# Last edge group handled on its 32 real partitions only, and the ring wrap-around folded into a helper shared by the two output paths

A Trainium2 kernel in Tile, reviewed for correctness before it was run.

## The reference

~~~python
import numpy as np
import jax
import jax.numpy as jnp
def _softmax(x, axis=-1):
    return jax.nn.softmax(x, axis=axis)
def _gelu(x):
    return jax.nn.gelu(x, approximate=True)
def _silu(x):
    return jax.nn.silu(x)
def _sigmoid(x):
    return jax.nn.sigmoid(x)
def _layernorm(x, axis=-1, eps=1e-05):
    m = jnp.mean(x, axis=axis, keepdims=True)
    v = jnp.var(x, axis=axis, keepdims=True)
    return (x - m) / jnp.sqrt(v + eps)
def _scatter_add(tgt, idx, src, axis=0):
    return tgt.at[idx].add(src)
def _segment_sum(src, seg, n):
    return jax.ops.segment_sum(src, seg, n)
kernel_name = 'mk_gnn_resnorm_d1_gnn_r8_658456'
def setup_inputs(seed: int=0):
    np.random.seed(seed)
    _w = jnp.asarray
    def _rec_inputs():
        import jax
        import jax.numpy as jnp
        _gk = jax.random.key(seed)
        x = -0.0005121 + 1.001 * jax.random.normal(jax.random.fold_in(_gk, 1), (12500, 64), jnp.float32)
        src = jax.random.randint(jax.random.fold_in(_gk, 2), (400000,), 0, 12500, jnp.int32)
        dst = jnp.minimum((12500 * jax.random.uniform(jax.random.fold_in(_gk, 3), (400000,)) ** 2.0).astype(jnp.int32), 99999)
        _o = jnp.argsort(dst, stable=True)
        src = src[_o]
        dst = dst[_o]
        edge_attr_64 = -9.77346e-05 + 0.999888 * jax.random.normal(jax.random.fold_in(_gk, 12), (400000, 64), jnp.float32)
        return (x, src, dst, edge_attr_64)
    x, src, dst, edge_attr_64 = _rec_inputs()
    def _L0_gnn_setup():
        import jax, jax.numpy as jnp
        import numpy as np
        N_NODES = 6250
        N_EDGES = 100000
        NDIM_IN = 64
        EDIM = 64
        NDIM_OUT = 64
        key = jax.random.key(seed)
        ks = jax.random.split(key, 8)
        def xav(k, shape):
            fan_in, fan_out = (shape[0], shape[-1])
            std = np.sqrt(2.0) * np.sqrt(2.0 / (fan_in + fan_out))
            return jax.random.normal(k, shape, dtype=jnp.float32) * std
        return {'nfeats': jax.random.normal(ks[0], (N_NODES, NDIM_IN), dtype=jnp.float32), 'efeats': jax.random.normal(ks[1], (N_EDGES, EDIM), dtype=jnp.float32), 'W_ne': xav(ks[2], (NDIM_IN + EDIM, NDIM_OUT)), 'W_attn': xav(ks[3], (2 * NDIM_IN + EDIM, 1)), 'b_attn': jnp.zeros((1,), dtype=jnp.float32), 'W_out': xav(ks[4], (NDIM_IN + NDIM_OUT, NDIM_OUT)), 'src': jax.random.randint(ks[5], (N_EDGES,), 0, N_NODES, dtype=jnp.int64 if jax.config.jax_enable_x64 else jnp.int32), 'dst': jax.random.randint(ks[6], (N_EDGES,), 0, N_NODES, dtype=jnp.int64 if jax.config.jax_enable_x64 else jnp.int32)}
    _L0_gnn_all = _L0_gnn_setup()
    _L0_gnn_in = {k: v for k, v in _L0_gnn_all.items() if k in ('W_ne', 'W_attn', 'b_attn', 'W_out')}
    del _L0_gnn_all
    return {'x': x, 'src': src, 'dst': dst, 'edge_attr_64': edge_attr_64, 'L0_gnn_W_ne': _L0_gnn_in['W_ne'], 'L0_gnn_W_attn': _L0_gnn_in['W_attn'], 'L0_gnn_b_attn': _L0_gnn_in['b_attn'], 'L0_gnn_W_out': _L0_gnn_in['W_out']}
def reference(x, src, dst, edge_attr_64, L0_gnn_W_ne, L0_gnn_W_attn, L0_gnn_b_attn, L0_gnn_W_out):
    import jax
    import jax.numpy as jnp
    def _L0_gnn_ref(nfeats, efeats, W_ne, W_attn, b_attn, W_out, src, dst):
        import jax, jax.numpy as jnp
        import numpy as np
        N_NODES = 6250
        N_EDGES = 100000
        NDIM_IN = 64
        EDIM = 64
        NDIM_OUT = 64
        N = nfeats.shape[0]
        h_src = nfeats[src]
        h_dst = nfeats[dst]
        z_att = jnp.concatenate([h_src, h_dst, efeats], axis=-1)
        e = jax.nn.leaky_relu(z_att @ W_attn + b_attn, negative_slope=0.01)[:, 0]
        m = jnp.concatenate([h_src, efeats], axis=-1) @ W_ne
        emax = jax.ops.segment_max(e, dst, num_segments=N)
        ex = jnp.exp(e - emax[dst])
        denom = jax.ops.segment_sum(ex, dst, num_segments=N)
        alpha = ex / denom[dst]
        z = jax.ops.segment_sum(alpha[:, None] * m, dst, num_segments=N)
        out = jax.nn.relu(jnp.concatenate([nfeats, z], axis=-1) @ W_out)
        return out
    x = _layernorm(x + _L0_gnn_ref(x, edge_attr_64, L0_gnn_W_ne, L0_gnn_W_attn, L0_gnn_b_attn, L0_gnn_W_out, src, dst), axis=-1)
    return x
_drawn_inputs = setup_inputs
def setup_inputs(seed=0):
    import zlib
    import numpy as np
    out = dict(_drawn_inputs(seed))
    spreads = {}
    factors = {}
    for name, (base, spread) in spreads.items():
        noise = np.random.default_rng([zlib.crc32(name.encode()), seed]).standard_normal(out[name].shape)
        drawn = base * np.exp(spread * noise) if base else spread * noise
        out[name] = jnp.asarray(drawn.astype(out[name].dtype))
    for name, factor in factors.items():
        out[name] = (out[name] * factor).astype(out[name].dtype)
    return out
~~~

## The kernel before

This version read memory that it had not written, or went out of bounds:

~~~text
RuntimeError: Attempt to read data for sbuf tensor zx_24088 (id: 2589) accessed memory that's potentially conflicting with
  - zx_23242 (line 162, id: 2484)
~~~

Parts that the change does not touch are left out, as marked.

~~~python
from contextlib import ExitStack, nullcontext
import concourse.bass as bass
import concourse.tile as tile
from concourse import mybir
from concourse.bass import ds
from concourse.masks import make_identity
from concourse._compat import with_exitstack
F32 = mybir.dt.float32
I32 = mybir.dt.int32
AF = mybir.ActivationFunctionType
OP = mybir.AluOpType
AX = mybir.AxisListType
P = 128
T = 4
GE = P * T
U = 16
LOOK = 4
SLOPE = 0.01
EPS = 1e-5
FAR = 2.0 ** 112
FLOOR = -1e31
S = 48
BG = 32
SG = 4
BS = 16
HQ = 4
EW = 65
ZB = 8
HB = 5
RING = 3072
NBC = 4
LATE = 8.0
NOW = 2
BF16 = mybir.dt.bfloat16
EngineType = mybir.EngineType
def sorted_path(ctx, tc, x, dst, idx, edge, w_ne, w_attn, b_attn, w_out, out, flag):
    nc = tc.nc
    N, D = x.shape
    E = edge.shape[0]
    NB = (N + P - 1) // P
    NFULL = N // P
    TAIL = N - NFULL * P
    NG = idx.shape[0]
    REST = E - (NG - 1) * GE
    RP = REST // T
    assert REST == P and NG % BG
    within = "a destination is a node"
    const = ctx.enter_context(tc.tile_pool(name="const", bufs=1))
    dram = ctx.enter_context(tc.tile_pool(name="dram", bufs=1, space=bass.MemoryType.DRAM))
    ident = const.tile([P, P], F32, name="ident")
    make_identity(nc, ident)
    ones_row = const.tile([1, P], F32, name="ones_row")
    nc.vector.memset(ones_row, 1.0)
    ones_col = const.tile([P, 1], F32, name="ones_col")
    nc.vector.memset(ones_col, 1.0)
    ENDS = ((3, 3, 3, 3), (3, 3, 3, 3), (2, 2, 1, 1))
# ... lines 57 to 66 left out
    eps_col = const.tile([P, 1], F32, name="eps_col")
    nc.vector.memset(eps_col, EPS)
    d3s = [const.tile([P, P + 2], I32, name=f"edges_of{i}") for i in range(2)]
    mrows = [const.tile([1, 2, P + 2], F32, name=f"tops{i}") for i in range(2)]
    srows = [const.tile([1, 2, P + 2], F32, name=f"dens{i}") for i in range(2)]
# ... lines 72 to 75 left out
    b_col = const.tile([P, 1], F32, name="b_col")
    wne = const.tile([P, D], F32, name="wne")
    wout = const.tile([D, 2, D], F32, name="wout")
    slots0 = const.tile([P, S], F32, name="slots0")
    nc.gpsimd.iota(slots0, pattern=[[1, S]], base=0, channel_multiplier=0,
                   allow_small_or_imprecise_dtypes=True)
    acc = const.tile([P, RING + S], F32, name="acc")
    xall = const.tile([P, NB, EW], F32, name="xall")
    table = dram.tile([NB * P, EW], F32, name="table")
    SD = (NB * P + 2 * S - 1) // S * S
    sdflat = dram.tile([SD], F32, name="sdflat")
    wins = [dram.tile([P, S], F32, name=f"wins{k}") for k in range((NG + P - 1) // P)]
    d0i = const.tile([1, NG], I32, name="d0i")
    lates = const.tile([P, len(sizes)], F32, name="lates")
    d0b = const.tile([P, NG], F32, name="d0b")
    fars = const.tile([P, len(sizes)], F32, name="fars")
    ups = const.tile([P, len(sizes)], F32, name="ups")
    earlies = const.tile([P, len(sizes)], F32, name="earlies")
    both = const.tile([P, D], F32, name="both")
    scrap_row = const.tile([1, 1], F32, name="scrap_row")
    loop = ExitStack()
    chunks = loop.enter_context(tc.tile_pool(name="chunks", bufs=2))
    feats = loop.enter_context(tc.tile_pool(name="feats", bufs=ZB))
    tiny = loop.enter_context(tc.tile_pool(name="tiny", bufs=2))
    psum = loop.enter_context(tc.tile_pool(name="psum", bufs=2, space=bass.MemoryType.PSUM))
# ... lines 101 to 107 left out
    fixed = psum.tile([P, 512], F32, name="fixed", bufs=1)
# ... lines 109 to 114 left out
    soft = psum.tile([P, 512], F32, name="soft", bufs=1)
    yraw, ev, scan1, scan2 = cut(soft, T * BG, P, P, P)
    yraw = yraw.rearrange("p (t g) -> p t g", t=T)
    lines = psum.tile([P, 512], F32, name="lines", bufs=1)
    ends, ini, farp, w_src = cut(lines, 2 * P, 4, P + 1, D)
    ends = ends[0:1].rearrange("o (k i) -> o k i", k=2)
    pps = psum.tile([P, 512], F32, name="pps", bufs=1)
# ... lines 122 to 124 left out
    def listed(k):
        g0, G = starts[k], sizes[k]
        srcs = chunks.tile([P, BS, 2 * T], I32, name="srcs", bufs=3)
        last = g0 + G == NG
        if last:
            nc.vector.memset(srcs, 0)
            nc.sync.dma_start(out=srcs[0:RP, G - 1], in_=idx[NG - 1, P - RP:P])
        for a in range(0, G - last, SG if k == 0 else G):
            b = min(a + (SG if k == 0 else G), G - last)
            nc.sync.dma_start(out=srcs[:, a:b], in_=idx[g0 + a:g0 + b].rearrange("g p c -> p g c"))
        return srcs
    def as_floats(k, srcs):
        G = sizes[k]
        nc.scalar.activation(pp[:, :, 0:G], srcs[:, 0:G, T:2 * T].rearrange("p g t -> p t g"), AF.Copy)
    def slots_of(k):
        g0, G = starts[k], sizes[k]
        drel = chunks.tile([P, T, BG], F32, name="drel", bufs=3)
        nc.vector.tensor_tensor(drel[:, :, 0:G], pp[:, :, 0:G],
                                d0b[:, g0:g0 + G].unsqueeze(1).to_broadcast([P, T, G]), op=OP.subtract)
        if g0 + G == NG:
            nc.vector.memset(drel[RP:2 * RP, :, G - 1:G], -1.0)
            nc.vector.memset(drel[2 * RP:P, :, G - 1:G], -1.0)
        nc.vector.tensor_reduce(fars[:, k:k + 1], drel[:, :, 0:G], axis=AX.XY, op=OP.max)
        nc.vector.tensor_scalar(fars[:, k:k + 1], fars[:, k:k + 1], 1.0 - widths[k], None, op0=OP.add)
        return drel
    def edges(g0, n):
        ze = feats.tile([P, SG, T, D], F32, name="ze", bufs=3)
        whole = min(n, NG - 1 - g0)
        if whole:
            nc.sync.dma_start(out=ze[:, 0:whole].rearrange("p g t f -> p g (t f)"),
                              in_=edge[g0 * GE:(g0 + whole) * GE, :].rearrange("(g p t) f -> p g (t f)", g=whole, t=T))
        if whole < n:
            nc.vector.memset(ze[:, n - 1], 0.0)
            nc.sync.dma_start(out=ze[0:RP, n - 1],
                              in_=edge[E - REST:E, :].rearrange("(p t) f -> p t f", t=T))
        return ze
    def gather(g0, n, srcs, b0, plain):
        zx = feats.tile([P, SG, T, EW + D], F32, name="zx")
        for g in range(n):
            for t in range(T):
                r = RP if g0 + g == NG - 1 else P
                at = srcs[0:r, g0 + g - b0, t:t + 1]
                nc.gpsimd.indirect_dma_start(
                    out=zx[0:r, g, t, 1:EW] if plain else zx[0:r, g, t, 0:EW], out_offset=None,
                    in_=x[:, :] if plain else table[:, :],
                    in_offset=bass.IndirectOffsetOnAxis(ap=at, axis=0))
        return zx
    fetched, early = {}, {}
    def ahead_of(g0, n, b0):
        Sk = widths[starts.index(b0)]
        ze = early.pop(g0) if g0 in early else edges(g0, n)
        wrow = tiny.tile([P, SG, S], F32, name="wrow")[:, :, 0:Sk]
        for k in range(g0 // P, (g0 + n - 1) // P + 1):
            a, b1 = max(g0, k * P), min(g0 + n, (k + 1) * P)
            by = nc.sync if b0 else nc.scalar
            by.dma_start(out=wrow[:, a - g0:b1 - g0, :],
                              in_=wins[k][a - k * P:b1 - k * P, 0:Sk].unsqueeze(0).to_broadcast([P, b1 - a, Sk]))
        fetched[g0] = ze, wrow
    def scores(g0, n, zx, drel, b0, plain):
        b = g0 - b0
        Sk = widths[starts.index(b0)]
        ze, wrow = fetched.pop(g0)
        nc.scalar.activation(win[:, 0:n, 0:Sk], wrow[:, 0:n, :], AF.Copy)
        nc.scalar.activation(zx[:, 0:n, :, EW:EW + D], ze[:, 0:n], AF.Copy)
        pr = feats.tile([P, SG, T, D], F32, name="pr", bufs=1)
        nc.vector.tensor_tensor(pr[:, 0:n], ze[:, 0:n],
                                w_edge.unsqueeze(1).to_broadcast([P, n, T, D]), op=OP.mult)
        nc.vector.tensor_reduce(ysum[:, 0:n], pr[:, 0:n], axis=AX.X, op=OP.add)
        if plain:
            nc.vector.tensor_tensor(pr[:, 0:n], zx[:, 0:n, :, 1:EW],
                                    w_src.unsqueeze(1).unsqueeze(1).to_broadcast([P, n, T, D]), op=OP.mult)
            nc.vector.tensor_reduce(zx[:, 0:n, :, 0], pr[:, 0:n], axis=AX.X, op=OP.add)
        nc.vector.tensor_tensor(ysum[:, 0:n], ysum[:, 0:n], zx[:, 0:n, :, 0], op=OP.add)
        hot = work.tile([P, SG, T, S], BF16, name="hot", bufs=HB)[:, :, :, 0:Sk]
        nc.vector.tensor_tensor(
            hot[:, 0:n], slots[:, 0:Sk].unsqueeze(1).unsqueeze(1).to_broadcast([P, n, T, Sk]),
            drel[:, :, b:b + n].rearrange("p t g -> p g t").unsqueeze(3).to_broadcast([P, n, T, Sk]),
            op=OP.is_equal)
        at = pr[:, :, :, 0:Sk]
        nc.vector.tensor_tensor(at[:, 0:n], hot[:, 0:n],
                                win[:, 0:n, 0:Sk].unsqueeze(2).to_broadcast([P, n, T, Sk]), op=OP.mult)
        sdst = tiny.tile([P, SG, T], F32, name="sdst")
        nc.vector.tensor_reduce(sdst[:, 0:n], at[:, 0:n], axis=AX.X, op=OP.add)
        nc.vector.tensor_tensor(yraw[:, :, b:b + n].rearrange("p t g -> p g t"), ysum[:, 0:n], sdst[:, 0:n], op=OP.add)
        return hot
    def in_order(row):
        return row.rearrange("o (g h) -> o h g", h=HQ)
    def to_line(line, col):
        nc.tensor.transpose(in_order(line), col, ident)
    def to_col(col, line):
        nc.tensor.transpose(col, line, ident[0:1, 0:1])
    def turned(table_):
        line = tiny.tile([1, 2, P], F32, name="line")
        nc.scalar.activation(line.rearrange("o k (h g) -> o k h g", h=HQ),
                             table_[:, :, 0:P].rearrange("o k (g h) -> o k h g", h=HQ), AF.Copy)
        for i in range(2):
            to_col(ini[:, i:i + 1], line[:, i, :])
    def neighbours(k):
        g0, G = starts[k], sizes[k]
        d3 = d3s[k % 2]
        last = g0 + G == NG
        if k and G < BS:
            nc.vector.memset(d3, N)
        n = G - 1 if last else G
        for h in range(HQ):
            r0 = 0
            if g0 == 0 and h == 0:
                nc.vector.memset(d3[0:1, 0:1], -1)
                nc.sync.dma_start(out=d3[0:1, 1:P + 2], in_=dst[0:P + 1].unsqueeze(0))
                r0 = 1
            if n > r0:
                at = dst[(g0 + r0) * GE + h * P - 1:(g0 + r0) * GE + h * P]
                nc.sync.dma_start(out=d3[h * BG + r0:h * BG + n, :],
                                  in_=bass.AP(at.tensor, at.offset, [[GE, n - r0], [1, P + 2]]))
        if last:
            nc.sync.dma_start(out=d3[n:n + 1, 0:P + 1], in_=dst[E - P - 1:E].unsqueeze(0))
    def between(k):
        d3 = d3s[k % 2]
        far = rows.tile([P, P + 2], F32, name="far")
        nc.scalar.activation(far, d3, AF.Copy, scale=FAR)
        nc.scalar.activation(farp, d3[:, 0:P + 1], AF.Copy, scale=FAR)
        nfar = tiny.tile([P, 1], F32, name="nfar")
        nc.scalar.activation(nfar, d3[:, P + 1:P + 2], AF.Copy, scale=-FAR)
        step = rows.tile([P, P + 1], F32, name="step", bufs=2)
        nc.vector.tensor_tensor_reduce(step, farp, far[:, 1:P + 2], 1.0, -3e38, OP.subtract, OP.max, ups[:, k:k + 1])
        same = rows.tile([P, P + 1], F32, name="same", bufs=2)
        nc.scalar.activation(same, step, AF.Relu, bias=1.0)
        pen = rows.tile([P, 2, P], F32, name="pen", bufs=2)
        nc.scalar.activation(pen[:, 0, :], far[:, 1:P + 1], AF.Identity, bias=far[:, 0:1], scale=-1.0)
        nc.scalar.activation(pen[:, 1, :], far[:, 1:P + 1], AF.Identity, bias=nfar)
        mask = rows.tile([P, 2, P], F32, name="mask", bufs=2)
# ... lines 256 to 260 left out
    def lines_of(step, same, pen, mask):
        rw = tiny.tile([1, 4, P], F32, name="rw")
# ... lines 263 to 265 left out
    def softmax(k, about, carry, fill):
        G = sizes[k]
        first = k == 0
        R = HQ * G
# ... lines 270 to 280 left out
        er = rows.tile([P, T, P // T], F32, name="turned")
# ... lines 282 to 287 left out
        bnd = rows.tile([P, 2], F32, name="bnd")
# ... lines 289 to 298 left out
        tops = rows.tile([P, P], F32, name="level")
        nc.vector.scalar_tensor_tensor(tops, pen[:, 1, :], ini[:, 1:2], scan1, op0=OP.add, op1=OP.max)
        dl = rows.tile([P, P], F32, name="turned")
        nc.vector.tensor_tensor(dl, ev, tops, op=OP.subtract)
        nc.scalar.activation(ev, dl, AF.Exp)
        if not first:
            over = tiny.tile([1, 2], F32, name="over")
            nc.vector.tensor_scalar(over[:, 0:1], rtm[:, 0:1], top[:, 0:1], 0.0, op0=OP.subtract, op1=OP.max)
            nc.scalar.activation(over[:, 1:2], over[:, 0:1], AF.Exp, scale=-1.0)
            nc.scalar.activation(den[:, 0:1], carry[1], AF.Copy, scale=over[:, 1:2])
        nc.vector.tensor_tensor_scan(scan1, same[:, 0:P], ev, 0.0, OP.mult, OP.add)
        nc.vector.tensor_tensor_scan(scan2[:, ::-1], same[:, 1:P + 1][:, ::-1], scan1[:, ::-1], 0.0, OP.mult, OP.max)
        bnd = rows.tile([P, 2], F32, name="bnd")
        nc.scalar.activation(bnd, scan2[:, 0:P:P - 1], AF.Copy)
        to_line(ends[:, 0, :], bnd[:, 1:2])
        to_line(ends[:, 1, :], bnd[:, 0:1])
        fill()
        nc.vector.tensor_tensor_scan(rts[:, 0:R][:, ::-1], rw[:, 3, 0:R][:, ::-1], ends[:, 1, 0:R][:, ::-1],
                                     0.0, OP.mult, OP.add)
        nc.vector.tensor_tensor_scan(den[:, 1:P + 1], rw[:, 2, :], ends[:, 0, :], den[:, 0:1] if not first else 0.0, OP.mult, OP.add)
        turned(srow)
        fill()
        nc.vector.scalar_tensor_tensor(scan1, mask[:, 1, :], ini[:, 1:2], scan2, op0=OP.mult, op1=OP.add)
        nc.vector.scalar_tensor_tensor(scan2, mask[:, 0, :], ini[:, 0:1], scan1, op0=OP.mult, op1=OP.add)
        share = rows.tile([P, P], F32, name="level")
        nc.vector.reciprocal(share, scan2)
        al = rows.tile([P, T, P // T], F32, name="turned")
# ... lines 326 to 329 left out
        if not first:
            both_ = scrap[0:1, 0:1]
            nc.vector.tensor_scalar(both_, rts[:, 0:1], den[:, 0:1], None, op0=OP.add)
            part = tiny.tile([1, 1], F32, name="part")
            nc.vector.reciprocal(part, both_)
            keep = tiny.tile([1, 1], F32, name="keep")
            nc.scalar.activation(keep, part, AF.Copy, scale=den[:, 0:1])
            to_col(ini[:, 2:3], keep.to_broadcast([1, P]))
            fac = ini[:, 2:3]
        return fac, (top[:, R:R + 1], den[:, R:R + 1])
    def weights(g0, n, hot, b0):
        b = g0 - b0
        Sk = widths[starts.index(b0)]
        w = work.tile([P, SG, T, S], F32, name="w", bufs=4)[:, :, :, 0:Sk]
        nc.vector.tensor_tensor(
            w[:, 0:n], hot[:, 0:n],
            alpha[:, :, b:b + n].rearrange("p t g -> p g t").unsqueeze(3).to_broadcast([P, n, T, Sk]),
            op=OP.mult)
        return w
    def bank(k):
        return psum.tile([P, SG, P], F32, name="pg", bufs=4)[:, :, 0:widths[k]]
    def products(k, pg, zx, w, groups):
        for g in groups:
            for t in range(T):
                if k + 2 < len(sizes):
                    nc.tensor.matmul(pg[:, g, :], zx[:, g, t, 1:EW + D], w[:, g, t, :],
                                     start=(t == 0), stop=(t == T - 1))
                else:
                    for at in (0, D):
                        nc.tensor.matmul(pg[at:at + D, g, :], zx[:, g, t, 1 + at:1 + at + D], w[:, g, t, :],
                                         start=(t == 0), stop=(t == T - 1))
    def add_in(g0, n, pg, b0, fac):
        Sk = widths[starts.index(b0)]
        _, vs = nc.values_load_multi_w_load_instructions(
            d0i[0:1, g0:g0 + n], engines=(EngineType.DVE,), min_val=0, max_val=RING - 1,
            skip_runtime_bounds_check_because=within)
        for g in range(n):
            if g == 0 and fac is not None:
                a1 = acc[:, ds(vs[0], 1)]
                nc.vector.tensor_scalar(a1, a1, fac, None, op0=OP.mult)
            ag = acc[:, ds(vs[g], Sk)]
            nc.vector.tensor_tensor(ag, ag, pg[:, g, :], op=OP.add)
    CB = 7
    before = ExitStack()
    pre = before.enter_context(tc.tile_pool(name="pre", bufs=2))
    attn = pre.tile([P, 3 * D], F32, name="attn", bufs=1)
    nc.scalar.dma_start(out=attn, in_=w_attn.rearrange("k o -> o k").to_broadcast([P, 3 * D]))
    nc.scalar.dma_start(out=b_col, in_=b_attn.unsqueeze(0).to_broadcast([P, 1]))
    nc.scalar.dma_start(out=wne, in_=w_ne)
    nc.scalar.dma_start(out=wout, in_=w_out.rearrange("(h k) o -> k h o", h=2))
    lists = {0: listed(0)}
    xts = []
    for c0 in range(0, NB, CB):
# ... lines 383 to 385 left out
        if c1 > NFULL:
            nc.vector.memset(xt[:, NFULL - c0:NB - c0, :], 0.0)
            nc.sync.dma_start(out=xt[0:TAIL, NFULL - c0, 1:EW], in_=x[NFULL * P:N, :])
        if f1 > c0:
            nc.sync.dma_start(
                out=xt[:, 0:f1 - c0, 1:EW],
                in_=x[c0 * P:f1 * P, :].rearrange("(b p) f -> p b f", p=P))
        xts.append(xt)
    nc.sync.dma_start(out=d0i, in_=dst.rearrange("(o n) -> o n", o=1)[:, 0:E:GE])
    lists[1] = listed(1)
    sd = const.tile([P, NB], F32, name="sd")
    NW = len(wins)
    d0p = const.tile([P, NW], I32, name="d0p")
    wks = [const.tile([P, S], F32, name=f"wk{k}") for k in range(NW)]
    nc.scalar.activation(w_dst, attn[:, D:2 * D], AF.Copy)
    nc.scalar.activation(w_src, attn[:, 0:D], AF.Copy)
    nc.scalar.activation(fixed[:, 0:S], slots0, AF.Copy)
    nc.scalar.activation(fixed[:, S:S + D], attn[:, 2 * D:3 * D], AF.Copy)
    nc.vector.memset(yraw, 0.0)
    with before:
# ... lines 406 to 409 left out
        def dots(c0, c1, by, to):
            prod = pre.tile([P, 2 * CB, D], F32, name="prod")
# ... lines 412 to 416 left out
        zero = pre.tile([1, SD - NB * P], F32, name="zero", bufs=1)
# ... lines 418 to 422 left out
        with tc.manual_schedule(engines={EngineType.DVE, EngineType.Pool, EngineType.Activation, EngineType.PE, EngineType.SP}):
# ... lines 424 to 428 left out
            psd = psum.tile([P, SG, P], F32, name="pg", bufs=4)[0:NB, 0, :]
            nc.tensor.transpose(psd, sd, ident)
            sdt = pre.tile([NB, P], F32, name="sdt", bufs=1)
# ... lines 432 to 442 left out
            d0f = pre.tile([1, NG], F32, name="d0f", bufs=1)
            nc.vector.tensor_copy(d0f, d0i)
            for g0 in range(0, NG, 3 * P):
                n = min(3 * P, NG - g0)
                pb = psum.tile([P, SG, P], F32, name="pg", bufs=4).rearrange("p k n -> p (k n)")
                nc.tensor.matmul(pb[:, :n], ones_row, d0f[:, g0:g0 + n], start=True, stop=True)
                nc.scalar.activation(d0b[:, g0:g0 + n], pb[:, :n], AF.Copy)
            turns_ = pre.tile([1, NG], F32, name="turns_", bufs=1)
# ... lines 451 to 458 left out
    work = loop.enter_context(tc.tile_pool(name="work", bufs=2))
    rows = loop.enter_context(tc.tile_pool(name="rows", bufs=1))
    with tc.issue_after(last_of_front):
        nc.vector.memset(acc, 0.0)
    pwt = psum.tile([P, SG, P], F32, name="pg", bufs=4)
    nc.tensor.transpose(pwt[0:D, 0, :], wne, ident)
    wt = work.tile([D, NBC, P], F32, name="xtt", bufs=3)
    nc.vector.tensor_copy(wt[:, 0, :], pwt[0:D, 0, :])
    nc.tensor.matmul(pwt[:, 1, 0:D], wt[:, 0, :], wout[:, 1, :], start=True, stop=True)
    nc.vector.tensor_copy(both, pwt[:, 1, 0:D])
    def late_of(k):
        nc.vector.tensor_scalar(lates[:, k:k + 1], d0b[:, starts[k] + sizes[k] - 1:starts[k] + sizes[k]],
                                float(S - RING - cleaned[-1] * P), None, op0=OP.add)
    def raised():
        worst = tiny.tile([P, 4], F32, name="worst")
        bad = tiny.tile([P, 4], F32, name="bad")
        for i, (col, op) in enumerate(((fars, OP.max), (ups, OP.max), (lates, OP.max), (earlies, OP.min))):
            nc.vector.tensor_reduce(worst[:, i:i + 1], col, axis=AX.X, op=op)
        nc.vector.tensor_scalar(bad[:, 0:3], worst[:, 0:3], 0.0, None, op0=OP.is_gt)
        nc.vector.tensor_scalar(bad[:, 3:4], worst[:, 3:4], 0.0, None, op0=OP.is_lt)
        pbad = psum.tile([P, SG, P], F32, name="pg", bufs=4)[0:1, 0, 0:4]
        nc.tensor.matmul(pbad, ones_col, bad, start=True, stop=True)
        some = tiny.tile([1, 1], F32, name="some")
        nc.vector.tensor_reduce(some, pbad, axis=AX.X, op=OP.max)
        nc.vector.tensor_scalar(some, some, 1.0, None, op0=OP.min)
        nc.vector.tensor_copy(flag, some)
    def finish0(c0):
        pxt = psum.tile([P, NBC, P], F32, name="pg", bufs=4)
        for j in range(min(NBC, NB - c0)):
            nc.tensor.transpose(pxt[0:D, j, :], xall[:, c0 + j, 1:EW], ident)
        return c0, pxt
    def finish1(c0, pxt):
        n = min(NBC, NB - c0)
        xtt = work.tile([D, NBC, P], F32, name="xtt", bufs=3)
        nc.scalar.activation(xtt[:, 0:n, :], pxt[0:D, 0:n, :], AF.Copy)
        return c0, xtt
    def front(c0, xtt, po):
        for j in range(min(NBC, NB - c0)):
            nc.tensor.matmul(po[:, j, :], xtt[:, j, :], wout[:, 0, :], start=True, stop=True)
        return c0, po
    def behind_front(c0, po):
        a0 = c0 * P % RING
        for j in range(min(NBC, NB - c0)):
            nc.tensor.matmul(po[:, j, :], acc[:, a0 + j * P:a0 + (j + 1) * P], both, start=False, stop=True,
                             skip_group_check=True)
        return c0, po
    def finish2(c0, xtt):
        n = min(NBC, NB - c0)
        a0 = c0 * P % RING
        if a0 == 0 and c0:
            nc.vector.tensor_tensor(acc[:, 0:S], acc[:, 0:S], acc[:, RING:RING + S], op=OP.add)
            nc.vector.memset(acc[:, RING:RING + S], 0.0)
        po = psum.tile([P, NBC, P], F32, name="pg", bufs=4)[:, 0:n, 0:D]
        for j in range(n):
            nc.tensor.matmul(po[:, j, :], xtt[:, j, :], wout[:, 0, :], start=True, stop=False)
            nc.tensor.matmul(po[:, j, :], acc[:, a0 + j * P:a0 + (j + 1) * P], both, start=False, stop=True)
        cleaned.append(c0 + n)
        return c0, po
    def finish3(c0, po, more=True):
        n = min(NBC, NB - c0)
        nf = min(n, NFULL - c0)
        a0 = c0 * P % RING
        if c0 * P + RING < N:
            nc.vector.memset(acc[:, a0:a0 + n * P], 0.0)
        nc.vector.scalar_tensor_tensor(po, po, 0.0, xall[:, c0:c0 + n, 1:EW], op0=OP.max, op1=OP.add)
        mean = tiny.tile([P, NBC], F32, name="mean")[:, 0:n]
        nc.vector.tensor_reduce(mean, po, axis=AX.X, op=OP.add)
        nc.vector.scalar_tensor_tensor(po, mean.unsqueeze(2).to_broadcast([P, n, D]), -1.0 / D, po, op0=OP.mult, op1=OP.add)
        sq = work.tile([P, NBC, D], F32, name="sq", bufs=2)
        nc.scalar.activation(sq[:, 0:n, :], po, AF.Square)
        var = tiny.tile([P, NBC], F32, name="var")[:, 0:n]
        nc.vector.tensor_reduce(var, sq[:, 0:n, :], axis=AX.X, op=OP.add)
        nc.scalar.activation(var, var, AF.Sqrt, scale=1.0 / D, bias=eps_col)
        if more:
            nc.scalar.activation(scrap_row[:, 0:1], ones_row[:, 0:1], AF.Exp)
        nc.vector.reciprocal(var, var)
        yo = work.tile([P, NBC, D], F32, name="yo", bufs=2)
        nc.vector.tensor_tensor(yo[:, 0:n, :], po, var.unsqueeze(2).to_broadcast([P, n, D]), op=OP.mult)
        if nf:
            nc.sync.dma_start(out=out[c0 * P:(c0 + nf) * P, :].rearrange("(b p) f -> p b f", p=P),
# ... lines 539 to 544 left out
    for c0 in range(0, NB, NBC):
        share = min(1.0, (c0 + NBC) * P / N) ** 0.5
        need = E * share + LATE * (E * share * (1.0 - share)) ** 0.5 + GE / 4
        while k + 1 < len(sizes) and starts[k + 1] * GE < need:
            k += 1
        due[k].append(c0)
    nc.vector.memset(earlies, 0.0)
    with loop:
# ... lines 553 to 582 left out
        with tc.manual_schedule(engines={EngineType.PE, EngineType.DVE, EngineType.Activation, EngineType.SP}):
# ... lines 584 to 592 left out
            for k, G in enumerate(sizes):
# ... lines 594 to 604 left out
                for i, (g0, n) in enumerate(lots[k]):
                    if g0 in follows:
                        ahead_of(*follows[g0])
                    if k == 0 and i == len(lots[k]) - 1:
                        for j in range(1, NW):
                            m = min(P, NG - j * P)
                            nc.sync.dma_start(out=wins[j][0:m, :], in_=wks[j][0:m])
                    hot = scores(g0, n, tiles[i], drel, b0, k == 0)
                    parts.append((g0, n, tiles[i], hot))
                    if i == 0:
                        about = lines_of(*about)
                        if turned_x:
                            ready_x, turned_x = finish1(*turned_x), None
                        if due[k] and not final:
                            nc.vector.tensor_scalar(earlies[:, k:k + 1], d0b[:, starts[k + 1]:starts[k + 1] + 1],
                                                    -float((due[k][-1] + NBC) * P), None, op0=OP.add)
                    if i == (0 if final else 1):
                        if more:
                            as_floats(k + 2, lists[k + 2])
                        if k + 1 < len(sizes):
                            after = between(k + 1)
                        if open_:
                            finish3(*open_)
                            open_ = None
                    if final and i == 1:
                        late_of(k)
                        raised()
                        fronts = [front(*ready_x, pps[:, T * BS:T * BS + NBC * D].rearrange("p (j d) -> p j d", d=D))]
                        c0 = ready_x[0] + NBC
                        assert NB - NBC // 2 <= c0 < NB
                        x1 = finish1(*finish0(c0))
                        fronts.append(front(*x1, pps[:, T * BS + 2 * P + D:512].rearrange("p (j d) -> p j d", d=D)))
# ... lines 637 to 639 left out
                if final:
                    nc.scalar.activation(scrap_row[:, 0:1], ones_row[:, 0:1], AF.Sqrt)
                    lasts = [(g0, n, zx, weights(g0, n, hot, b0)) for g0, n, zx, hot in parts]
                sums.extend(behind)
                behind.clear()
                if final:
                    for i, (g0, n, zx, w) in enumerate(lasts):
                        pg = bank(k)
                        products(k, pg, zx, w, range(n))
                        sums.append((g0, n, pg, b0, fac if i == 0 else None))
                    break
                add_up()
                if after:
                    about = after
                    at_ends(*about)
                if done and ready_x:
                    assert done.pop(0) == ready_x[0]
                    open_, ready_x = finish2(*ready_x), None
                if not ready_x and cleaned[-1] < NB:
                    turned_x = finish0(cleaned[-1])
                late_of(k)
                for i, (g0, n, zx, hot) in enumerate(parts):
                    w = weights(g0, n, hot, b0)
                    if i < NOW:
                        pg = bank(k)
                        products(k, pg, zx, w, range(n))
                        sums.append((g0, n, pg, b0, fac if i == 0 else None))
                    else:
                        later.append([k, g0, n, zx, w, b0, 0, None])
                if more:
                    ready[k + 2] = slots_of(k + 2)
            add_up()
            assert done == [c0 for c0, _ in fronts] and open_ is None
            for part in fronts:
                behind_front(*part)
        for part in fronts:
            finish3(*part, more=False)
def general_path(ctx, tc, x, dst, idx, edge, w_ne, w_attn, b_attn, w_out, out):
    nc = tc.nc
    N, D = x.shape
    E = edge.shape[0]
    NB = (N + P - 1) // P
    NFULL = N // P
    TAIL = N - NFULL * P
    NG = idx.shape[0]
    NSLOT = U + LOOK
    RW = D + 2
    AW = D + RW
    const = ctx.enter_context(tc.tile_pool(name="const", bufs=1))
    dram = ctx.enter_context(tc.tile_pool(name="dram", bufs=1, space=bass.MemoryType.DRAM))
    ident = const.tile([P, P], F32, name="ident")
    make_identity(nc, ident)
    attn = const.tile([P, 3 * D], F32, name="attn")
    nc.sync.dma_start(out=attn, in_=w_attn.rearrange("k o -> o k").to_broadcast([P, 3 * D]))
    b_col = const.tile([P, 1], F32, name="b_col")
    nc.sync.dma_start(out=b_col, in_=b_attn.unsqueeze(0).to_broadcast([P, 1]))
    wne = const.tile([P, D], F32, name="wne")
    nc.scalar.dma_start(out=wne[0:D, :], in_=w_ne[D:2 * D, :])
    nc.scalar.dma_start(out=wne[D:2 * D, :], in_=w_ne[0:D, :])
    wout = const.tile([D, 2, D], F32, name="wout")
    nc.scalar.dma_start(out=wout, in_=w_out.rearrange("(h k) o -> k h o", h=2))
    w_edge = attn[:, 2 * D:3 * D].unsqueeze(1)
    part = const.tile([P, 1], F32, name="part")
    nc.gpsimd.iota(part, pattern=[[0, 1]], base=0, channel_multiplier=1,
                   allow_small_or_imprecise_dtypes=True)
    blkbase = const.tile([P, NB + 1], F32, name="blkbase")
    nc.gpsimd.iota(blkbase, pattern=[[P, NB + 1]], base=0, channel_multiplier=0,
                   allow_small_or_imprecise_dtypes=True)
    negslot = const.tile([P, 1], F32, name="negslot")
    nc.vector.tensor_scalar(negslot, part, -FAR, None, op0=OP.mult)
    blk_col = const.tile([P, 1], F32, name="blk_col")
    nc.vector.tensor_scalar(blk_col, part, -float(NB), None, op0=OP.add)
    acc = const.tile([P, NB + 1, AW], F32, name="acc")
    nc.gpsimd.memset(acc, 0.0)
    st = const.tile([P, NB + 1, 3], F32, name="st")
    nc.vector.memset(st[:, :, 0:2], 0.0)
    nc.vector.memset(st[:, :, 2:3], FLOOR)
    table = dram.tile([NB * P, RW], F32, name="table")
    xt = const.tile([P, NB, RW], F32, name="xt")
    nc.vector.memset(xt[:, NFULL:NB, :], 0.0)
    nc.vector.memset(xt[:, :, D + 1:D + 2], 1.0)
    CB = 14
    with tc.tile_pool(name="pre", bufs=2) as pre:
        for c0 in range(0, NB, CB):
# ... lines 724 to 732 left out
            for k, to in ((0, xt[:, c0:c1, D]), (1, st[:, c0:c1, 0])):
                prod = pre.tile([P, CB, D], F32, name="prod")
# ... lines 735 to 743 left out
    first_k = const.tile([P, 1], F32, name="first_k")
    end_k = const.tile([P, 1], F32, name="end_k")
    off_col = const.tile([P, 1], F32, name="off_col")
    total = const.tile([1, 1], I32, name="total")
    NJ = (NG + P - 1) // P
    NGF = E // GE
    with tc.tile_pool(name="rng", bufs=1) as rng, \
            tc.tile_pool(name="rngp", bufs=1, space=bass.MemoryType.PSUM) as rngp:
        dg = rng.tile([P, NJ, GE], I32, name="dg")
        gmin = rng.tile([P, NJ], F32, name="gmin")
        gmax = rng.tile([P, NJ], F32, name="gmax")
# ... lines 755 to 769 left out
        pmin = rngp.tile([P, NJ, P], F32, name="pmin")
        pmax = rngp.tile([P, NJ, P], F32, name="pmax")
# ... lines 772 to 774 left out
        lo = rng.tile([P, 1], F32, name="lo")
        hi = rng.tile([P, 1], F32, name="hi")
        nc.vector.tensor_scalar(lo, part, float(P), None, op0=OP.mult)
        nc.vector.tensor_scalar(hi, part, float(P), float(P - 1), op0=OP.mult, op1=OP.add)
        gno = rng.tile([P, NJ, P], F32, name="gno")
        nc.gpsimd.iota(gno, pattern=[[P, NJ], [1, P]], base=1, channel_multiplier=0,
                       allow_small_or_imprecise_dtypes=True)
        met = rng.tile([P, NJ, P], F32, name="met")
        mark = rng.tile([P, NJ, P], F32, name="mark")
        nc.vector.tensor_scalar(met, pmin, hi, None, op0=OP.is_le)
        nc.vector.scalar_tensor_tensor(met, pmax, lo, met, op0=OP.is_ge, op1=OP.mult)
        last = rng.tile([P, 1], F32, name="last")
        nfirst = rng.tile([P, 1], F32, name="nfirst")
        first = rng.tile([P, 1], F32, name="first")
        cnt = rng.tile([P, 1], F32, name="cnt")
# ... lines 790 to 797 left out
        ones = rng.tile([P, P], F32, name="ones")
        nc.gpsimd.memset(ones, 1.0)
        upto = rng.tile([P, P], F32, name="upto")
        nc.gpsimd.affine_select(out=upto, in_=ones, pattern=[[1, P]], compare_op=OP.is_ge,
                                fill=0.0, base=0, channel_multiplier=-1)
        pend = rngp.tile([P, 1], F32, name="pend")
# ... lines 804 to 807 left out
        ptot = rngp.tile([1, 1], F32, name="ptot")
        nc.tensor.matmul(ptot, ones[:, 0:1], cnt, start=True, stop=True)
        nc.vector.tensor_copy(total, ptot)
    kk = const.tile([P, NSLOT], F32, name="kk")
    nc.gpsimd.iota(kk, pattern=[[1, NSLOT]], base=0, channel_multiplier=0,
                   allow_small_or_imprecise_dtypes=True)
    ent = const.tile([1, NSLOT, 4], I32, name="ent")
    ent_next = const.tile([1, NSLOT, 4], I32, name="ent_next")
    nc.vector.memset(ent_next, 0)
    ring_idx = [const.tile([P, 2 * T], I32, name=f"ring_idx{u}") for u in range(U)]
    ring = [const.tile([P, T, AW], F32, name=f"ring{u}") for u in range(U)]
    work = ctx.enter_context(tc.tile_pool(name="work", bufs=2))
    tiny = ctx.enter_context(tc.tile_pool(name="tiny", bufs=4))
    def entries(psum, to):
        hit = tiny.tile([P, NSLOT], F32, name="hit")
        nc.vector.tensor_scalar(hit, kk, end_k, None, op0=OP.is_lt)
        nc.vector.scalar_tensor_tensor(hit, kk, first_k, hit, op0=OP.is_ge, op1=OP.mult)
        pe = psum.tile([1, 2, 64], F32, name="pe", bufs=1)
        nc.tensor.matmul(pe[:, 0, 0:NSLOT], off_col, hit, start=True, stop=True)
        nc.tensor.matmul(pe[:, 1, 0:NSLOT], blk_col, hit, start=True, stop=True)
        grp = tiny.tile([1, NSLOT], F32, name="grp")
# ... lines 829 to 846 left out
    def scores(psum, i):
# ... lines 848 to 850 left out
        dcol = tiny.tile([P, T], F32, name="dcol")
        nc.vector.tensor_scalar(dcol, xi[:, T:2 * T], blkbase[:, ds(b, 1)], None, op0=OP.subtract)
        pd = psum.tile([P, T, P], F32, name="pd")
        for t in range(T):
            nc.tensor.transpose(pd[:, t, :], dcol[:, t:t + 1].to_broadcast([P, P]), ident)
        pen = work.tile([P, T, P], F32, name="pen")
        nc.scalar.activation(pen, pd, AF.Abs, bias=negslot, scale=FAR)
        prod = work.tile([P, T, D], F32, name="prod")
        nc.vector.tensor_tensor(prod, z[:, :, 0:D], w_edge.to_broadcast([P, T, D]), op=OP.mult)
        s = tiny.tile([P, T], F32, name="s")
        nc.vector.tensor_reduce(s, prod, axis=AX.X, op=OP.add)
        nc.vector.tensor_tensor(s, s, z[:, :, 2 * D], op=OP.add)
        psc = psum.tile([P, T, P], F32, name="psc")
# ... lines 864 to 866 left out
    def maxima(b, pd, pen, psc):
        m = work.tile([P, T, P], F32, name="m")
        gm = tiny.tile([P, 1], F32, name="gm")
# ... lines 870 to 873 left out
        y = tiny.tile([P, 1], F32, name="y")
        nc.vector.tensor_tensor(y, gm, sb[:, 0:1], op=OP.add)
        top = tiny.tile([P, 1], F32, name="top")
        nc.vector.scalar_tensor_tensor(top, y, SLOPE, y, op0=OP.mult, op1=OP.max)
        nc.vector.tensor_tensor(top, top, sb[:, 2:3], op=OP.max)
        bias = tiny.tile([P, 3], F32, name="bias")
# ... lines 880 to 882 left out
        low = work.tile([P, T, P], F32, name="low")
        nc.scalar.activation(low, m, AF.Exp, bias=bias[:, 1:2], scale=SLOPE)
        corr = tiny.tile([P, 1], F32, name="corr")
        nc.scalar.activation(corr, bias[:, 2:3], AF.Exp)
        return low, corr
    def weights(psum, pd, low):
        w = work.tile([P, T, P], F32, name="w")
        nc.vector.tensor_tensor(w, pd, low, op=OP.max)
        pw = psum.tile([P, T, P], F32, name="pw")
        for t in range(T):
            nc.tensor.transpose(pw[:, t, :], w[:, t, :], ident)
        wt = work.tile([P, T, P], F32, name="wt")
        nc.scalar.activation(wt, pw, AF.Copy)
        return wt
    def sums(psum, i, b, corr, wt):
        pg = psum.tile([P, AW], F32, name="pg", bufs=1)
        for t in range(T):
            nc.tensor.matmul(pg, wt[:, t, :], ring[i][:, t, :], start=(t == 0), stop=(t == T - 1))
        return b, corr, pg
    def add(b, corr, pg):
        ab = acc[:, ds(b, 1), :].rearrange("p o c -> p (o c)")
        nc.vector.scalar_tensor_tensor(ab, ab, corr, pg, op0=OP.mult, op1=OP.add)
    with tc.tile_pool(name="psum", bufs=2, space=bass.MemoryType.PSUM) as psum:
# ... lines 906 to 933 left out
    with tc.tile_pool(name="fin", bufs=2) as fin, \
            tc.tile_pool(name="finp", bufs=2, space=bass.MemoryType.PSUM) as finp:
        NBC = 4
        for c0 in range(0, NB, NBC):
            n = min(NBC, NB - c0)
            bs = slice(c0, c0 + n)
            rden = fin.tile([P, NBC], F32, name="rden")
            nc.vector.tensor_scalar(rden[:, :n], acc[:, bs, AW - 1], 1e-30, None, op0=OP.max)
            nc.vector.reciprocal(rden[:, :n], rden[:, :n])
            gn = fin.tile([P, NBC, 2 * D], F32, name="gn")
            nc.vector.tensor_tensor(gn[:, :n, :], acc[:, bs, 0:2 * D],
                                    rden[:, :n].unsqueeze(2).to_broadcast([P, n, 2 * D]), op=OP.mult)
            pgt = finp.tile([P, NBC, P], F32, name="pgt")
            pxt = finp.tile([D, NBC, P], F32, name="pxt")
# ... lines 948 to 950 left out
            gt = fin.tile([P, NBC, P], F32, name="gt")
            nc.scalar.activation(gt[:, :n, :], pgt[:, :n, :], AF.Copy)
            xtt = fin.tile([D, NBC, P], F32, name="xtt")
            nc.scalar.activation(xtt[:, :n, :], pxt[:, :n, :], AF.Copy)
            pz = finp.tile([D, NBC, P], F32, name="pz")
            nc.tensor.matmul(pz[:, :n, :], wne, gt[:, :n, :], start=True, stop=True)
            zt = fin.tile([D, NBC, P], F32, name="zt")
            nc.vector.tensor_copy(zt[:, :n, :], pz[:, :n, :])
            po = finp.tile([P, NBC, D], F32, name="po")
# ... lines 960 to 962 left out
            yv = fin.tile([P, NBC, D], F32, name="yv")
            nc.vector.scalar_tensor_tensor(yv[:, :n, :], po[:, :n, :], 0.0, xt[:, bs, 0:D],
                                           op0=OP.max, op1=OP.add)
            stat = fin.tile([P, 2, NBC], F32, name="stat")
# ... lines 967 to 971 left out
            sq = fin.tile([P, NBC, D], F32, name="sq")
# ... lines 973 to 1001 left out
):
    nc = tc.nc
    mark = ctx.enter_context(tc.tile_pool(name="mark", bufs=1))
    flag = mark.tile([1, 1], I32, name="flag")
# ... lines 1006 to 1024 left out
def kernel(x, src, dst, edge_attr_64, L0_gnn_W_ne, L0_gnn_W_attn, L0_gnn_b_attn, L0_gnn_W_out):
# ... lines 1026 to 1041 left out
    for name, a in arrays.items():
        a = np.ascontiguousarray(a)
        maps[f"in_{name}_dram"] = a
        args.append(nc.dram_tensor(f"in_{name}_dram", a.shape, mybir.dt.from_np(a.dtype),
                                   kind="ExternalInput").ap())
    args.append(nc.dram_tensor("out_0_dram", arrays["x"].shape, F32, kind="ExternalOutput").ap())
# ... lines 1048 to 1052 left out
~~~

## The change

The last group of 512 edge slots holds only 128 edges, on 32 partitions. Scores, weights and products for that group now touch just those rows, so no padding in `ze` or `zx` has to be written or read. The spill past the end of the `acc` ring is moved into `unwrap`, which both `finish2` and the early-started final blocks call. The spill area is cleared only when another lap of the ring will follow.

~~~diff
--- before.py
+++ after.py
@@ -153,9 +153,8 @@
         if whole:
             nc.sync.dma_start(out=ze[:, 0:whole].rearrange("p g t f -> p g (t f)"),
                               in_=edge[g0 * GE:(g0 + whole) * GE, :].rearrange("(g p t) f -> p g (t f)", g=whole, t=T))
         if whole < n:
-            nc.vector.memset(ze[:, n - 1], 0.0)
             nc.sync.dma_start(out=ze[0:RP, n - 1],
                               in_=edge[E - REST:E, :].rearrange("(p t) f -> p t f", t=T))
         return ze
     def gather(g0, n, srcs, b0, plain):
@@ -179,34 +178,38 @@
             by = nc.sync if b0 else nc.scalar
             by.dma_start(out=wrow[:, a - g0:b1 - g0, :],
                               in_=wins[k][a - k * P:b1 - k * P, 0:Sk].unsqueeze(0).to_broadcast([P, b1 - a, Sk]))
         fetched[g0] = ze, wrow
+    def rows_of(g0, n):
+        assert g0 + n < NG or n == 1
+        return RP if g0 + n == NG else P
     def scores(g0, n, zx, drel, b0, plain):
         b = g0 - b0
+        r = rows_of(g0, n)
         Sk = widths[starts.index(b0)]
         ze, wrow = fetched.pop(g0)
-        nc.scalar.activation(win[:, 0:n, 0:Sk], wrow[:, 0:n, :], AF.Copy)
-        nc.scalar.activation(zx[:, 0:n, :, EW:EW + D], ze[:, 0:n], AF.Copy)
+        nc.scalar.activation(win[0:r, 0:n, 0:Sk], wrow[0:r, 0:n, :], AF.Copy)
+        nc.scalar.activation(zx[0:r, 0:n, :, EW:EW + D], ze[0:r, 0:n], AF.Copy)
         pr = feats.tile([P, SG, T, D], F32, name="pr", bufs=1)
-        nc.vector.tensor_tensor(pr[:, 0:n], ze[:, 0:n],
-                                w_edge.unsqueeze(1).to_broadcast([P, n, T, D]), op=OP.mult)
-        nc.vector.tensor_reduce(ysum[:, 0:n], pr[:, 0:n], axis=AX.X, op=OP.add)
+        nc.vector.tensor_tensor(pr[0:r, 0:n], ze[0:r, 0:n],
+                                w_edge[0:r].unsqueeze(1).to_broadcast([r, n, T, D]), op=OP.mult)
+        nc.vector.tensor_reduce(ysum[0:r, 0:n], pr[0:r, 0:n], axis=AX.X, op=OP.add)
         if plain:
             nc.vector.tensor_tensor(pr[:, 0:n], zx[:, 0:n, :, 1:EW],
                                     w_src.unsqueeze(1).unsqueeze(1).to_broadcast([P, n, T, D]), op=OP.mult)
             nc.vector.tensor_reduce(zx[:, 0:n, :, 0], pr[:, 0:n], axis=AX.X, op=OP.add)
-        nc.vector.tensor_tensor(ysum[:, 0:n], ysum[:, 0:n], zx[:, 0:n, :, 0], op=OP.add)
+        nc.vector.tensor_tensor(ysum[0:r, 0:n], ysum[0:r, 0:n], zx[0:r, 0:n, :, 0], op=OP.add)
         hot = work.tile([P, SG, T, S], BF16, name="hot", bufs=HB)[:, :, :, 0:Sk]
         nc.vector.tensor_tensor(
-            hot[:, 0:n], slots[:, 0:Sk].unsqueeze(1).unsqueeze(1).to_broadcast([P, n, T, Sk]),
-            drel[:, :, b:b + n].rearrange("p t g -> p g t").unsqueeze(3).to_broadcast([P, n, T, Sk]),
+            hot[0:r, 0:n], slots[0:r, 0:Sk].unsqueeze(1).unsqueeze(1).to_broadcast([r, n, T, Sk]),
+            drel[0:r, :, b:b + n].rearrange("p t g -> p g t").unsqueeze(3).to_broadcast([r, n, T, Sk]),
             op=OP.is_equal)
         at = pr[:, :, :, 0:Sk]
-        nc.vector.tensor_tensor(at[:, 0:n], hot[:, 0:n],
-                                win[:, 0:n, 0:Sk].unsqueeze(2).to_broadcast([P, n, T, Sk]), op=OP.mult)
+        nc.vector.tensor_tensor(at[0:r, 0:n], hot[0:r, 0:n],
+                                win[0:r, 0:n, 0:Sk].unsqueeze(2).to_broadcast([r, n, T, Sk]), op=OP.mult)
         sdst = tiny.tile([P, SG, T], F32, name="sdst")
-        nc.vector.tensor_reduce(sdst[:, 0:n], at[:, 0:n], axis=AX.X, op=OP.add)
-        nc.vector.tensor_tensor(yraw[:, :, b:b + n].rearrange("p t g -> p g t"), ysum[:, 0:n], sdst[:, 0:n], op=OP.add)
+        nc.vector.tensor_reduce(sdst[0:r, 0:n], at[0:r, 0:n], axis=AX.X, op=OP.add)
+        nc.vector.tensor_tensor(yraw[0:r, :, b:b + n].rearrange("p t g -> p g t"), ysum[0:r, 0:n], sdst[0:r, 0:n], op=OP.add)
         return hot
     def in_order(row):
         return row.rearrange("o (g h) -> o h g", h=HQ)
     def to_line(line, col):
@@ -339,25 +342,26 @@
         return fac, (top[:, R:R + 1], den[:, R:R + 1])
     def weights(g0, n, hot, b0):
         b = g0 - b0
         Sk = widths[starts.index(b0)]
+        r = rows_of(g0, n)
         w = work.tile([P, SG, T, S], F32, name="w", bufs=4)[:, :, :, 0:Sk]
         nc.vector.tensor_tensor(
-            w[:, 0:n], hot[:, 0:n],
-            alpha[:, :, b:b + n].rearrange("p t g -> p g t").unsqueeze(3).to_broadcast([P, n, T, Sk]),
+            w[0:r, 0:n], hot[0:r, 0:n],
+            alpha[0:r, :, b:b + n].rearrange("p t g -> p g t").unsqueeze(3).to_broadcast([r, n, T, Sk]),
             op=OP.mult)
         return w
     def bank(k):
         return psum.tile([P, SG, P], F32, name="pg", bufs=4)[:, :, 0:widths[k]]
-    def products(k, pg, zx, w, groups):
+    def products(k, pg, zx, w, groups, r=P):
         for g in groups:
             for t in range(T):
                 if k + 2 < len(sizes):
                     nc.tensor.matmul(pg[:, g, :], zx[:, g, t, 1:EW + D], w[:, g, t, :],
                                      start=(t == 0), stop=(t == T - 1))
                 else:
                     for at in (0, D):
-                        nc.tensor.matmul(pg[at:at + D, g, :], zx[:, g, t, 1 + at:1 + at + D], w[:, g, t, :],
+                        nc.tensor.matmul(pg[at:at + D, g, :], zx[0:r, g, t, 1 + at:1 + at + D], w[0:r, g, t, :],
                                          start=(t == 0), stop=(t == T - 1))
     def add_in(g0, n, pg, b0, fac):
         Sk = widths[starts.index(b0)]
         _, vs = nc.values_load_multi_w_load_instructions(
@@ -491,24 +495,28 @@
         n = min(NBC, NB - c0)
         xtt = work.tile([D, NBC, P], F32, name="xtt", bufs=3)
         nc.scalar.activation(xtt[:, 0:n, :], pxt[0:D, 0:n, :], AF.Copy)
         return c0, xtt
+    def unwrap(c0):
+        if c0 and c0 * P % RING == 0:
+            nc.vector.tensor_tensor(acc[:, 0:S], acc[:, 0:S], acc[:, RING:RING + S], op=OP.add)
+            if c0 * P + RING < N:
+                nc.vector.memset(acc[:, RING:RING + S], 0.0)
     def front(c0, xtt, po):
         for j in range(min(NBC, NB - c0)):
             nc.tensor.matmul(po[:, j, :], xtt[:, j, :], wout[:, 0, :], start=True, stop=True)
         return c0, po
     def behind_front(c0, po):
         a0 = c0 * P % RING
+        unwrap(c0)
         for j in range(min(NBC, NB - c0)):
             nc.tensor.matmul(po[:, j, :], acc[:, a0 + j * P:a0 + (j + 1) * P], both, start=False, stop=True,
                              skip_group_check=True)
         return c0, po
     def finish2(c0, xtt):
         n = min(NBC, NB - c0)
         a0 = c0 * P % RING
-        if a0 == 0 and c0:
-            nc.vector.tensor_tensor(acc[:, 0:S], acc[:, 0:S], acc[:, RING:RING + S], op=OP.add)
-            nc.vector.memset(acc[:, RING:RING + S], 0.0)
+        unwrap(c0)
         po = psum.tile([P, NBC, P], F32, name="pg", bufs=4)[:, 0:n, 0:D]
         for j in range(n):
             nc.tensor.matmul(po[:, j, :], xtt[:, j, :], wout[:, 0, :], start=True, stop=False)
             nc.tensor.matmul(po[:, j, :], acc[:, a0 + j * P:a0 + (j + 1) * P], both, start=False, stop=True)
@@ -644,9 +652,9 @@
                 behind.clear()
                 if final:
                     for i, (g0, n, zx, w) in enumerate(lasts):
                         pg = bank(k)
-                        products(k, pg, zx, w, range(n))
+                        products(k, pg, zx, w, range(n), rows_of(g0, n))
                         sums.append((g0, n, pg, b0, fac if i == 0 else None))
                     break
                 add_up()
                 if after:
~~~

## The check

The check is the build for the chip, then a run in the instruction-level simulator with its race detector on. The run must end, and the outputs must be finite and agree with the reference within bounds. The ways it can end:

A. it passes
B. a data race: two accesses to the same memory (SBUF, PSUM or DRAM) that nothing orders, a PSUM bank conflict among them
C. a semaphore race: a wait that different increments can meet, or an increment or clear that is not ordered with a wait and can change what the wait sees
D. deadlock or hang: instructions wait on each other for ever, whether the build finds the cycle, the simulator stops, or the run times out
E. NaN or inf turns up in an output or on the way
F. wrong values: finite, but they differ from the reference by more than the check allows
G. a read of memory that was never written or still holds another tile's data, or an access out of bounds
H. the build refuses the kernel: no space, an operand or instruction that the hardware rules do not allow, or a check of the builder such as low-precision accumulation
I. the chip stops the program with an error

## The review, before the run

**Sizes.** E = 400000 and GE = 512 give NG = 782, REST = 128 and RP = 32. N = 12500 gives NB = 98. RING = 3072 is 24 blocks. The visible `ENDS` sums to 12, 12 and 6 groups, and 752 = 47 × 16 remain. The last lot is then n = 1 at g0 = 781, so the assert in `rows_of` should hold.

**The reported read.** For the last lot r = 32.
- `gather` writes `zx[0:r, g, t, 0:EW]`.
- ScalarE writes `zx[0:r, 0:n, :, EW:EW + D]` from `ze[0:r, 0:n]`, which the DMA fills on exactly those rows.
- `products` reads columns 1..128 of `zx[0:r]` and of `w[0:r]`, all written.
- `hot`, `pr`, `sdst` and `ysum` are written and read on 0:r.
- The full-row `plain` branch is only for k == 0.

The old fault is closed.

**Rows 32..127 of yraw.** They are no longer written for the last group. `yraw` lives in `soft` (bufs=1), was cleared once by `nc.vector.memset(yraw, 0.0)`, and holds finite scores of the previous chunk. In `neighbours`, `nc.vector.memset(d3, N)` puts these rows in a padding segment of node N, after all real edges. They cannot enter a real maximum or sum, and `weights` never reads their alpha. Safe.

**Shapes.** `w_edge[0:r].unsqueeze(1)` keeps the rank of the old expression, and `slots[0:r, 0:Sk]` likewise. A K = 32 fp32 matmul from partition 0 is legal. The two `at` halves write different quadrants, so their start flags do not disturb each other.

**Ring.** c0 = 96 gives 12288 % 3072 = 0, so `unwrap` in `behind_front` is needed. It runs after `add_up()`. Columns 0:512 were cleared by `finish3(72)`, since 9216 + 3072 < 12500. The spill area was cleared by `unwrap(72)`. At 96 the skipped memset is harmless. DVE add then PE read is a tracked dependency with no cycle.

**Slots.** Without the memset, the DMA is the first writer of the last `ze`. This removes a DVE step and adds no wait.

**PSUM written-bits in the fronts: the least trusted place.** `front` issues, for each j, `nc.tensor.matmul(po[:, j, :], xtt[:, j, :], wout[:, 0, :], start=True, stop=True)`. Both `po` views are slices of `pps`, a single 512-column fp32 tile, which is one 2 KiB bank: columns 64..319 for c0 = 92 and 384..511 for c0 = 96. All outputs cover all four quadrants.

The Trainium skill's page "PSUM — Partial Sum Buffer" says that a first-flag matmul clears the written-bits of the whole bank on the quadrants it touches, while the data stays. A later matmul without the flag overwrites where the bit is clear.

There are six starts: j = 0..3 for c0 = 92, then j = 0..1 for c0 = 96. Each clears the bits of those before it. After the sixth, only the columns of block 97 keep their bits.

`behind_front` then runs `start=False, stop=True, skip_group_check=True`. For blocks 92..96 the bits are clear, so `acc @ both` replaces `x @ W_out[:D]` instead of adding to it. Only block 97 accumulates. Five blocks, 640 of 12500 nodes, would lose the node half of the product before the ReLU and layer norm. The values stay finite and are far off.

`finish2` avoids this by issuing its start and its accumulation back to back for each j. `skip_group_check=True` silences the check that could have objected. The change leaves `front` as it was. The earlier run stopped while scoring, so these accumulations were probably never reached. A pass would need the simulator to clear bits only on the written columns.

**Flag path.** A raised flag should lead to `general_path`, which could hide the error. Nothing in the drawn data clearly raises it.

Chances: A 27%, B 2%, C 1%, D 2%, E 3%, F 58%, G 4%, H 2%, I 1%.

Forecast: F

## The result

The version gave wrong values.

~~~text
output 0 (12500, 64): relative error 1.253e-01 (under 2e-2 is asked for); farthest at (11828, 8): -1.355455756187439 for 2.2059707641601562
~~~

## The repair

A later version passed the same check. Against the failing version:

~~~diff
--- before.py
+++ after.py
@@ -495,21 +495,22 @@
         n = min(NBC, NB - c0)
         xtt = work.tile([D, NBC, P], F32, name="xtt", bufs=3)
         nc.scalar.activation(xtt[:, 0:n, :], pxt[0:D, 0:n, :], AF.Copy)
         return c0, xtt
     def unwrap(c0):
         if c0 and c0 * P % RING == 0:
             nc.vector.tensor_tensor(acc[:, 0:S], acc[:, 0:S], acc[:, RING:RING + S], op=OP.add)
             if c0 * P + RING < N:
                 nc.vector.memset(acc[:, RING:RING + S], 0.0)
-    def front(c0, xtt, po):
+    def front(c0, xtt, po, opens):
         for j in range(min(NBC, NB - c0)):
-            nc.tensor.matmul(po[:, j, :], xtt[:, j, :], wout[:, 0, :], start=True, stop=True)
+            nc.tensor.matmul(po[:, j, :], xtt[:, j, :], wout[:, 0, :], start=opens and j == 0, stop=False,
+                             skip_group_check=True)
         return c0, po
     def behind_front(c0, po):
         a0 = c0 * P % RING
         unwrap(c0)
         for j in range(min(NBC, NB - c0)):
             nc.tensor.matmul(po[:, j, :], acc[:, a0 + j * P:a0 + (j + 1) * P], both, start=False, stop=True,
                              skip_group_check=True)
         return c0, po
     def finish2(c0, xtt):
@@ -631,23 +632,23 @@
                             as_floats(k + 2, lists[k + 2])
                         if k + 1 < len(sizes):
                             after = between(k + 1)
                         if open_:
                             finish3(*open_)
                             open_ = None
                     if final and i == 1:
                         late_of(k)
                         raised()
-                        fronts = [front(*ready_x, pps[:, T * BS:T * BS + NBC * D].rearrange("p (j d) -> p j d", d=D))]
+                        fronts = [front(*ready_x, pps[:, T * BS:T * BS + NBC * D].rearrange("p (j d) -> p j d", d=D), True)]
                         c0 = ready_x[0] + NBC
                         assert NB - NBC // 2 <= c0 < NB
                         x1 = finish1(*finish0(c0))
-                        fronts.append(front(*x1, pps[:, T * BS + 2 * P + D:512].rearrange("p (j d) -> p j d", d=D)))
+                        fronts.append(front(*x1, pps[:, T * BS + 2 * P + D:512].rearrange("p (j d) -> p j d", d=D), False))
                 fac, carry = softmax(k, about, carry, meanwhile)
                 while later:
                     some_products()
                 if final:
                     nc.scalar.activation(scrap_row[:, 0:1], ones_row[:, 0:1], AF.Sqrt)
                     lasts = [(g0, n, zx, weights(g0, n, hot, b0)) for g0, n, zx, hot in parts]
                 sums.extend(behind)
                 behind.clear()
                 if final:
~~~

## Why

**The fault.** `front` opens six accumulation sums in one PSUM bank and marks every one as a fresh start: `nc.tensor.matmul(po[:, j, :], xtt[:, j, :], wout[:, 0, :], start=True, stop=True)`. The second half of each sum comes much later, in `behind_front`, with `start=False`.

**Where the sums lie.** N = 12500 gives NB = 98. The assert `NB - NBC // 2 <= c0 < NB` and steps of NBC = 4 put the two fronts at c0 = 92 and c0 = 96. Both outputs are slices of `pps`, one tile of 512 fp32 columns, which is exactly one 2 KiB bank.
- With T * BS = 64, the first front takes columns 64..319, for blocks 92 to 95.
- The second takes columns 384..511, for blocks 96 and 97.
- Each output spans all 128 partitions, so every matmul touches all four quadrants.

**Order of events.** The Trainium skill's page "PSUM — Partial Sum Buffer" states the rule: a starting matmul clears the written-bits of the whole bank on the quadrants it writes, and leaves the data. A later matmul without the start flag overwrites where the bit is clear.
1. Block 92 starts and sets the bits of its 64 columns.
2. Block 93 starts and clears them. The same happens through blocks 94, 95, 96 and 97.
3. After the sixth start, only block 97's columns still have their bits set.
4. `behind_front` multiplies `acc` by `both` with `start=False`. In blocks 92 to 96 the bits are clear, so the edge part replaces the node part. Only block 97 adds.

`finish3` then applies the ReLU, the residual and the layer norm to a sum that lacks `x @ W_out[:D]`. The result is finite and wrong on 5 × 128 = 640 rows.

**Fit with the message.** Row 11828 is in block 92, since 92 × 128 = 11776. That is the first sum opened, and later starts clear it. The row also speaks against the lines of the change. The last 128 edges end near node 12500: at about 16 edges per node there they reach roughly 8 nodes, all in block 97. The added `unwrap` in `behind_front` acts only at c0 = 96.

**The repair.** `start=opens and j == 0`, with `True` for the first front and `False` for the second, leaves one start in the bank. That start clears every bit. The other five opening matmuls find their columns clear, overwrite them and set the bits. All six `behind_front` matmuls then accumulate. This cures the fault, because it changes which matmuls overwrite and which add.

In `front`, `stop=False` does not change the arithmetic on trn2: the same page reports no observable effect of that flag. `skip_group_check=True`, by its name, turns off a check of groups, and alone should correct no value. Whether the repair would pass the check without it is not run. The `opens` parameter only carries the flag.

`unwrap`, `rows_of` and the row limits are unchanged in the passing version, so they were not the cause. `front` already stood in the version before the change, which stopped earlier on the `zx` read.

**Not settled.** No run prints the full set of wrong rows, so the list of blocks 92 to 96 is worked out from the rule. Only the farthest row is observed.

## On a chip

Yes, this would do harm on a chip: the skill's PSUM page reports, as measured on trn2, that a second start in a bank and quadrant makes the first group's next matmul overwrite its partial sum, with no error raised. Blocks 92 to 96 would come out wrong silently; no chip run is shown.

## The review in hindsight

The review forecast F, and the result and the repair bear out its cause. The deciding step was to add up the columns of `pps` and see that both fronts share one bank. It then counted the starts: "There are six starts: j = 0..3 for c0 = 92, then j = 0..1 for c0 = 96. Each clears the bits of those before it."

It looked beyond the edited lines. `front` is context in the diff, and the review noted that the previous run had probably never reached these accumulations. It predicted that block 92 would be wrong, and the farthest row, 11828, is in that block. The comparison with `finish2`, which starts and accumulates back to back, explains why the blocks that `finish2` handles do not meet this fault.

One remaining doubt, whether the simulator clears the whole bank or only the written columns, was stated openly as a way to pass. The failing run and the passing version together answer it, since clearing only the written columns would have left the failing version's sums intact.

## What to carry to other kernels

When accumulation groups are opened early and closed later, list every matmul or transpose with the start flag, and every transpose of 1- or 2-byte elements whatever its flag, that falls in the same bank and quadrants between the opening and the closing. On trn2 each one clears the written-bits of all of them, so one idiom is to give the flag only to the first matmul issued in each bank and quadrant and let the others, on disjoint columns, overwrite where the bits are clear; check that the flagged matmul really runs first and covers every quadrant that the others write. Look hard at places that pass `skip_group_check=True`, and, when a run stopped on an early fault, review the code after that point as if it had never been tested.
